# Convolutional block with pooling pyramid, depthwise tap stages and spatial self-attention

A Trainium2 kernel in raw Bass, and a series of changes to it. Each change is traced through the code, then its result is given.

Three phases run over eight images: `phase_a` normalises the input and makes a SiLU stem, `phase_b` builds three pooled levels in DRAM, and `phase_c` does the convolutions, the depthwise taps and the attention. `phase_c` is pipelined by image: `step(i, conv, attn, chained)` convolves image `i`, runs attention for image `i - 1` and starts the pooling chain of image `i + 1`, with a first step without attention and two closing steps. Each of the 16 depthwise stages of an image has a centre tap, counted once in `taps_centre`, and two outer taps on the vector engine (DVE), counted in `taps`. The tensor engine (PE) rotates through three PSUM slots, the scalar engine (ACT) applies activations, Pool forms low parts and box sums, and the sync engine loads and stores. In `phase_c`, named semaphores with a fixed count per image order the exchanges between engines.

## The inputs

The reference program's inputs, by name, type and shape:

~~~text
x: float32 [8, 256, 32, 32]
L0_conv_w_sta: float32 [128, 256, 1, 1]
L0_conv_b_sta: float32 [128]
L0_conv_w_cv1: float32 [256, 512, 1, 1]
L0_conv_b_cv1: float32 [256]
L0_conv_w_cv2: float32 [256, 512, 1, 1]
L0_conv_b_cv2: float32 [256]
L0_conv_w_cvend: float32 [256, 512, 1, 1]
L0_conv_b_cvend: float32 [256]
L0_conv_w_dwh: float32 [512, 1, 1, 3]
L0_conv_b_dwh: float32 [512]
L0_conv_w_dwv: float32 [512, 1, 3, 1]
L0_conv_b_dwv: float32 [512]
L0_conv_w_ddwh: float32 [512, 1, 1, 3]
L0_conv_b_ddwh: float32 [512]
L0_conv_w_ddwv: float32 [512, 1, 3, 1]
L0_conv_b_ddwv: float32 [512]
L0_conv_w_c1: float32 [512, 512, 1, 1]
L0_conv_b_c1: float32 [512]
L1_conv_w1: float32 [256, 256]
L1_conv_w2: float32 [256, 256]
~~~

## The kernel

This version passes the check below. Parts that the changes do not touch are left out, as marked.

~~~python
import concourse.bass as bass
from concourse import mybir
from contextlib import ExitStack
F32 = mybir.dt.float32
F32R = mybir.dt.float32r
ALU = mybir.AluOpType
ACT = mybir.ActivationFunctionType
AX = mybir.AxisListType.X
RMAX = bass.bass_isa.ReduceOp.max
P = 128
B = 8
C = 256
CT = C // P
H = W = 32
N = H * W
HALF = 512
C4 = 512
KT = C4 // P
LEVELS = 3
WP = W + 4
GROUP = C // 32
T_POOL = 0.9
K2 = 25
LOWEST = -3.4028235e38
STAGES = 4
COLUMNS = {"b_sta": 1, "b_cv1": CT, "b_cv2": CT, "b_cvend": CT, "b_c1": KT,
           "taps": STAGES * KT * 3, "b_taps": STAGES * KT}
SPLIT = {"w1": (CT, C), "w2": (CT, C), "cvend": (KT, C), "c1": (KT, C4), "cv2": (KT, C)}
EXP_LN, SILU = "natural_log_exp_and_others", "silu_and_others"
class Signal:
    def __init__(self, sem, per, credit=0):
        self.sem, self.per, self.credit = sem, per, credit
    def at(self, image, k):
        return image * self.per + k + self.credit
class Steps:
    def __init__(self, eng, counted, image, k=0):
        self.eng, self.counted, self.image, self.k = eng, counted, image, k
    def did(self, ins):
        self.k += 1
        ins.then_inc(self.counted.sem, 1)
    def wait(self):
        self.eng.wait_ge(self.counted.sem, self.counted.at(self.image, self.k))
MIX = 7
def wait(eng, sig, image, k):
    eng.wait_ge(sig.sem, sig.at(image, k))
def image2d(ap):
    return ap.rearrange("p (h w) -> p h w", w=W)
class Chain:
    def __init__(self, ctx, nc):
        def sb(name, shape):
            return ctx.enter_context(nc.sbuf_tensor(name, shape, F32))
        def counted(name, per):
            return Signal(ctx.enter_context(nc.semaphore("chain_" + name)), per)
# ... lines 54 to 68 left out
        self.borders = ctx.enter_context(nc.semaphore("chain_borders"))
        self.gate = ctx.enter_context(nc.semaphore("chain_gate"))
        self.n_borders = 2 + 2 * LEVELS + 1
    def inner(self, k):
        return self.wide[:, k, :, 2:2 + W]
# ... lines 74 to 81 left out
    def pad_first(self, act, i):
        wait(act, self.loaded, i, 16)
        self.nc.scalar.copy(self.inner(0), image2d(self.stem[:, :])).then_inc(self.padded.sem, 1)
        self.nc.scalar.copy(self.zero[:, :, 2:2 + W], image2d(self.stem[:, :])).then_inc(self.padded.sem, 1)
    def pad_next(self, act, i, level):
        wait(act, self.done, i, MIX * level)
        act.sem_inc(self.gate, 1)
        self.nc.scalar.copy(self.zero[:, :, 2:2 + W], self.inner(level)).then_inc(self.padded.sem, 1)
# ... lines 90 to 100 left out
    def box_sums_end(self, pool, i, level):
# ... lines 102 to 104 left out
        self.add(own, self.sum_b[:, :, :], self.sum_b[:, :, :], self.tall_sum[:, 4:H + 4])
    def add(self, own, out, in0, in1, first=False):
        if not first:
            own.wait()
# ... lines 109 to 141 left out
class Pooled:
    ORDER = (0, 2, 1, 3)
    def __init__(self, ctx, nc, levels, chain):
        self.nc, self.chain = nc, chain
        self.second = ctx.enter_context(nc.sbuf_tensor("pooled", [P, N], F32))
        self.shared = ctx.enter_context(nc.sbuf_tensor("q_all", [P, KT, N], F32R))
        self.other = None
        self.second_in = Signal(ctx.enter_context(nc.semaphore("pooled_second_in")), 16)
        self.others_in = Signal(ctx.enter_context(nc.semaphore("pooled_others_in")), 16)
        self.stored = [ctx.enter_context(nc.semaphore(f"stored{u}")) for u in range(2)]
        self.hi_done = Signal(ctx.enter_context(nc.semaphore("pooled_hi")), KT)
        self.lo_done = Signal(ctx.enter_context(nc.semaphore("pooled_lo")), KT)
# ... lines 154 to 156 left out
    def load_others(self, sp, i):
        sp.dma_start(self.shared[:, 2:4].bitcast(F32), self.levels[i, :, 1:LEVELS + 1:2]).then_inc(self.others_in.sem, 16)
    def hi(self, k):
        return {0: self.other[:, 2], 1: self.shared[:, 0], 2: self.other[:, 0], 3: self.shared[:, 1]}[k]
# ... lines 161 to 166 left out
    def split_hi(self, act, i, n):
        k = self.ORDER[n]
        if k:
            wait(act, self.second_in if k == 2 else self.others_in, i, 16)
        self.nc.scalar.copy(image2d(self.hi(k)), self.raw(k)).then_inc(self.hi_done.sem, 1)
    def split_lo(self, dve, i, n):
# ... lines 173 to 176 left out
def phase_a(nc, x, w, consts, keep, levels, rmc, box, chain, pooled):
    with ExitStack() as ctx:
        def sb(name, shape, dt=F32):
            return ctx.enter_context(nc.sbuf_tensor(name, shape, dt))
        def sem(name):
            return ctx.enter_context(nc.semaphore(name))
# ... lines 183 to 198 left out
        ps = ctx.enter_context(nc.psum_tensor("ps_a", [P, 2, N], F32))
        ps_mean = ctx.enter_context(nc.psum_tensor("ps_mean", [P, HALF], F32))
        ps_var = ctx.enter_context(nc.psum_tensor("ps_var", [P, HALF], F32))
# ... lines 202 to 226 left out
        def _(sp):
            for i in range(B):
                sp.dma_start(x_all[:, i], x_v[i]).then_inc(x_in[i], 16)
            sp.dma_start(box_raw[:, :], consts["box"]).then_inc(box_in, 16)
            sp.dma_start(keep["cv1"][:, :, :], rows("cv1")).then_inc(weights_in, 16)
            sp.wait_ge(xn_done, 3 * CT)
            for k in SPLIT:
                sp.dma_start(raw[k], rows(k)).then_inc(weights_in, 16)
            def store(n, u):
                sp.wait_ge(stem_done, n + 3)
                sp.dma_start(levels[n], stem[u][:, :]).then_inc(stored[u], 16)
            store(0, 0)
            store(1, 1)
            sp.wait_ge(stored[0], 16)
            sp.dma_start(chain.stem[:, :], levels[0]).then_inc(chain.loaded.sem, 16)
            with sp.Fori(1, B // 2) as pair:
                for u in range(2):
                    store(pair * 2 + u, u)
        @block.scalar
        def _(act):
            loads = [(keep["group"][:, :], consts["group"]), (w_sta[:, :, :], rows("sta")),
                     (keep["columns"][:, :], w["columns"]), (keep["ident"][:, :], consts["ident"])]
            for dst, src in loads:
                act.dma_start(dst, src).then_inc(sta_in, 16)
            nc.scalar.preload_act_table_set(SILU)
            act.wait_ge(sta_in, 16 * len(loads))
            act.sem_inc(stem_done, 2)
            def silu(n, u):
                act.wait_ge(sta_done, n + 3)
                if u is not n:
                    act.wait_ge(max_done, n - 1)
                nc.scalar.activation(stem[u][:, :], ps[:, u], ACT.Silu, bias=keep["b_sta"]).then_inc(stem_done, 1)
            silu(0, 0)
            silu(1, 1)
            act.wait_ge(weights_in, 16 * (1 + len(SPLIT)))
            for k in SPLIT:
                nc.scalar.copy(keep[k + "_hi"][:, :, :], raw[k]).then_inc(split_done, 1)
            act.wait_ge(chain.borders, chain.n_borders)
            chain.pad_first(act, 0)
            with act.Fori(1, B // 2) as pair:
                for u in range(2):
                    act.wait_ge(stored[u], pair * 16)
                    silu(pair * 2 + u, u)
        @block.tensor
        def _(pe):
            def statistics(g):
                pe.wait_ge(mv_done, (g + 1) * group * CT)
                nc.tensor.matmul(ps_mean[:, of_group(g)], keep["group"][:, :], mv[:, of_group(g), 0],
                                 start=True, stop=True).then_inc(mean_done, 1)
                pe.wait_ge(dev_done, 3 * (g + 1))
                nc.tensor.matmul(ps_var[:, of_group(g)], keep["group"][:, :], spread[:, of_group(g)],
                                 start=True, stop=True).then_inc(var_done, 1)
            def convolve(n, u):
                pe.wait_ge(xn_done, CT * n + CT)
                pe.wait_ge(stem_done, n + 1)
                for h in range(2):
                    for k in range(CT):
                        last = nc.tensor.matmul(ps[:, u, h * HALF:(h + 1) * HALF], w_sta[:, k, :],
                                                xn[:, u, k, h * HALF:(h + 1) * HALF], start=(k == 0), stop=(k == CT - 1))
                last.then_inc(sta_done, 1)
            pe.sem_inc(sta_done, 2)
            pe.wait_ge(stem_done, 2)
            statistics(0)
            for n in range(group - 1):
                convolve(n, n % 2)
            statistics(1)
            convolve(group - 1, (group - 1) % 2)
            with pe.Fori(group // 2, B // 2) as pair:
                for u in range(2):
                    convolve(pair * 2 + u, u)
        @block.gpsimd
        def _(pool):
            nc.gpsimd.memset(keep["minus_half"][:, :], -0.5).then_inc(rstd_done, 1)
            chain.set_sum_borders()
            pool.wait_ge(rstd_done, 1)
            def inverse_deviations(g):
                pool.wait_ge(eps_done, g + 1)
                nc.gpsimd.tensor_tensor(rstd[:, of_group(g)], spread[:, of_group(g)], keep["minus_half"][:, of_group(g)],
                                        ALU.pow).then_inc(rstd_done, 1)
            def low_parts(names):
                for k in names:
                    pool.wait_ge(split_done, list(SPLIT).index(k) + 1)
                    nc.gpsimd.tensor_tensor(keep[k + "_lo"][:, :, :], raw[k], keep[k + "_hi"][:, :, :].bitcast(F32),
                                            ALU.subtract).then_inc(low_done, 1)
            inverse_deviations(0)
            low_parts(("w1", "w2"))
            inverse_deviations(1)
            chain.box_sums_start(pool, 0, 0)
            low_parts(("cvend", "c1", "cv2"))
        @block.vector
        def _(dve):
# ... lines 318 to 323 left out
            def deviations(g):
# ... lines 325 to 332 left out
                dve.wait_ge(dev_done, 3 * g + 1)
                nc.vector.tensor_tensor(dev[:, part], dev[:, part], dev[:, part], ALU.mult).then_inc(dev_done, 1)
                dve.wait_ge(dev_done, 3 * g + 2)
                nc.vector.tensor_tensor(spread[:, part], dev[:, part], mv[:, part, 1], ALU.add).then_inc(dev_done, 1)
                dve.wait_ge(var_done, g + 1)
                nc.vector.tensor_scalar(spread[:, part], ps_var[:, part], 1e-5, None, ALU.add).then_inc(eps_done, 1)
            def shifts(g):
                part = of_group(g)
                dve.wait_ge(rstd_done, g + 2)
                nc.vector.scalar_tensor_tensor(shift[:, part], ps_mean[:, part], -1.0, rstd[:, part], ALU.mult, ALU.mult).then_inc(shift_done, 1)
                dve.wait_ge(shift_done, g + 1)
            def normalise(n):
                u = n % 2
                dve.wait_ge(sta_done, n + 1)
                for t in range(CT):
                    at = n * CT + t
                    nc.vector.tensor_scalar(xn[:, u, t], x_all[:, n, t], rstd[:, at:at + 1], shift[:, at:at + 1],
                                            ALU.mult, ALU.add).then_inc(xn_done, 1)
            def maximum(n):
                dve.wait_ge(stem_done, n + 3)
                nc.vector.reduce_max(rmc[:, n:n + 1], stem[n % 2][:, :], AX).then_inc(max_done, 1)
# ... lines 354 to 377 left out
def phase_b(nc, keep, levels, rmc, box, chain, pooled):
    with ExitStack() as ctx:
        def sb(name, shape, dt=F32):
            return ctx.enter_context(nc.sbuf_tensor(name, shape, dt))
        def sem(name):
            return ctx.enter_context(nc.semaphore("b_" + name))
# ... lines 384 to 397 left out
        ps_t = ctx.enter_context(nc.psum_tensor("ps_t", [P, 2, N], F32))
        ps_e = ctx.enter_context(nc.psum_tensor("ps_e", [P, N], F32))
        ps_ey = ctx.enter_context(nc.psum_tensor("ps_ey", [P, N], F32))
# ... lines 401 to 410 left out
        block = ctx.enter_context(nc.Block())
        def images(eng, head, step, tail, unroll_final=False):
            def level_of(level, final):
                def one(h, u, m=None):
# ... lines 415 to 431 left out
        def _(sp):
            def load(q, u):
                n = q * 2 + u
                sp.wait_ge(turned, n + 1)
                sp.wait_ge(stored[u], q * 16 + 16)
                sp.dma_start(y_in[:, u], levels[n]).then_inc(loaded[u], 16)
            def store(q, u):
                n = q * 2 + u
                sp.wait_ge(y_done, n + 3)
                sp.dma_start(levels[n + B], y_out[:, u]).then_inc(stored[u], 16)
            def head(level, final):
                for u in range(2):
                    load(level * (B // 2) + 1, u)
                if final:
                    pooled.load_second(sp, 0)
            def step(level, q, h, u, m, behind, ahead, final):
                if m is None or m < (B - 4 if final else B - 2):
                    load(q + 2, u)
                if final and m == 3:
                    sp.wait_ge(stored[0], 16 * ((B // 2) * LEVELS + 1))
                    pooled.load_others(sp, 0)
                if behind:
                    store(q - 1 + u, 1 - u)
            for u in range(2):
                load(0, u)
            images(sp, head, step, lambda level, q, final: store(q - 1, 1), unroll_final=True)
# ... lines 458 to 495 left out
            def step(level, q, h, u, m, behind, ahead, final):
                sum_e(q, u)
                if ahead == 2:
                    turn(q + 1, u)
                if behind:
                    sum_ey(q - 1 + u, 1 - u)
# ... lines 502 to 530 left out
            def step(level, q, h, u, m, behind, ahead, final):
                estimate(q, u)
                if ahead == 2:
                    exponent(q + 1, u)
                if ahead:
                    product_hi(q + u, 1 - u)
                if m == B - 3:
                    chain.average(act, 0, level)
                if m == B - 2 and not final:
                    chain.pad_next(act, 0, level + 1)
# ... lines 541 to 544 left out
        def _(pool):
            def e_low(q, u):
                pool.wait_ge(e_hi_done, q * 2 + u + 1)
                nc.gpsimd.tensor_tensor(e_lo[:, u], e[:, u], e_hi[:, u].bitcast(F32), ALU.subtract).then_inc(e_lo_done, 1)
            def product_low(q, u):
                pool.wait_ge(ey_hi_done, q * 2 + u + 1)
                nc.gpsimd.tensor_tensor(ey_lo[:, u], ey[:, u], ey_hi[:, u].bitcast(F32), ALU.subtract).then_inc(ey_lo_done, 1)
            def head(level, final):
                pool.wait_ge(tile_max_done, level + 1)
                pool.sem_inc(gate, 1)
                nc.gpsimd.partition_all_reduce(batch_max[:, :], tile_max[:, :], P, RMAX).then_inc(batch_max_done, 1)
                e_low(level * (B // 2), 0)
                e_low(level * (B // 2), 1)
                product_low(level * (B // 2), 0)
            def step(level, q, h, u, m, behind, ahead, final):
                if ahead == 2:
                    e_low(q + 1, u)
                if ahead:
                    product_low(q + u, 1 - u)
                if m == 0:
                    chain.box_sums_end(pool, 0, level)
                if m == B - 2 and not final:
                    chain.box_sums_start(pool, 0, level + 1)
            pool.sem_inc(ey_lo_done, 2)
            nc.gpsimd.memset(eps[:, :], 1e-6).then_inc(eps_set, 1)
            images(pool, head, step, lambda level, q, final: None)
        @block.vector
        def _(dve):
            def product(q, u):
                n = q * 2 + u
                dve.wait_ge(exp_done, n + 1)
                dve.wait_ge(ey_lo_done, n + 1)
                nc.vector.tensor_tensor(ey[:, u], ps_t[:, u], e[:, u], ALU.mult).then_inc(ey_done, 1)
            def residual(q, u):
                n = q * 2 + u
                dve.wait_ge(r_done, n * 2 + 2)
                dve.wait_ge(y_done, n + 1)
                nc.vector.scalar_tensor_tensor(newton[:, u], ps_e[:, :], 1e-6, r[:, u], ALU.add, ALU.mult).then_inc(newton_done, 1)
            def improve(q, u):
                n = q * 2 + u
                dve.wait_ge(newton_done, n * 2 + 3)
                nc.vector.scalar_tensor_tensor(newton[:, u], newton[:, u], 2.0, r[:, u], ALU.subtract, ALU.mult).then_inc(newton_done, 1)
            def divide(q, u):
                n = q * 2 + u
                dve.wait_ge(newton_done, n * 2 + 4)
                dve.wait_ge(sum_ey_done, n + 3)
                dve.wait_ge(stored[u], q * 16 + 16 * (B // 2))
                nc.vector.scalar_tensor_tensor(y_out[:, u], newton[:, u], -1.0, ps_ey[:, :], ALU.mult, ALU.mult).then_inc(y_done, 1)
            def maximum(q, h, u):
                dve.wait_ge(y_done, q * 2 + u + 3)
                nc.vector.reduce_max(rmc[:, bass.ds(h * 2 + u, 1)], y_out[:, u], AX).then_inc(col_max_done, 1)
# ... lines 596 to 600 left out
            def step(level, q, h, u, m, behind, ahead, final):
# ... lines 602 to 607 left out
                if m == 0:
                    chain.column_maxima(dve, 0, level)
                if behind and not final:
                    maximum(q - 1 + u, h - 1 + u, 1 - u)
                if m == B - 3:
                    chain.mixture(dve, 0, level)
            def tail(level, q, final):
                divide(q - 1, 1)
                if not final:
                    maximum(q - 1, B // 2 - 1, 1)
            dve.sem_inc(ey_done, 2)
# ... lines 619 to 622 left out
def kept_tensors(ctx, nc):
    shapes = {"ident": [P, P], "group": [P, P], "cv1": [P, KT, C],
              "columns": [P, sum(COLUMNS.values())], "minus_half": [P, B * CT]}
    keep = {k: ctx.enter_context(nc.sbuf_tensor("k_" + k, v, F32)) for k, v in shapes.items()}
    at = 0
    for k, n in COLUMNS.items():
        keep[k] = keep["columns"][:, at:at + n]
        at += n
    keep["taps"] = keep["taps"].rearrange("p (s t k) -> p s t k", s=STAGES, t=KT)
    keep["b_taps"] = keep["b_taps"].rearrange("p (s t) -> p s t", s=STAGES)
    for k, (tiles, cols) in SPLIT.items():
        for part in ("_hi", "_lo"):
            keep[k + part] = ctx.enter_context(nc.sbuf_tensor("k_" + k + part, [P, tiles, cols], F32R))
# ... lines 636 to 640 left out
    near_x = np.abs(np.arange(W)[:, None] - np.arange(W)[None, :]) <= 2
    near_r = np.abs(np.arange(P // W)[:, None] + 2 - np.arange(8)[None, :]) <= 2
    return {"ident": ident, "group": group, "box": np.kron(near_r, near_x).astype(np.float32)}
def columns(inputs):
    import numpy as np
    def tiles(a):
        return a.reshape(-1, P).T
    cols = [tiles(inputs["L0_conv_b_" + k]) for k in ("sta", "cv1", "cv2", "cvend", "c1")]
    names = ("dwh", "dwv", "ddwh", "ddwv")
    cols += [inputs["L0_conv_w_" + k].reshape(KT, P, 3).transpose(1, 0, 2).reshape(P, -1) for k in names]
    cols += [tiles(inputs["L0_conv_b_" + k]) for k in names]
    return np.ascontiguousarray(np.concatenate(cols, axis=1))
BEFORE, TILES = 7, N // P
ORDER = (2, 3, 0, 1)
def phase_c(nc, x, out, keep, levels, chain, pooled):
    with ExitStack() as ctx:
        def sb(name, shape, dt=F32):
            return ctx.enter_context(nc.sbuf_tensor(name, shape, dt))
        def signal(name, per, credit=0):
            return Signal(ctx.enter_context(nc.semaphore("c_" + name)), per, credit)
        y = sb("y", [P, KT, N])
        a = sb("a", [P, KT, N])
        x1 = sb("x1", [P, CT, N])
        f_all = sb("f_all", [P, KT, N], F32R)
        q_all = pooled.shared
# ... lines 666 to 685 left out
        slots = [ctx.enter_context(nc.psum_tensor(f"slot{n}", [P, N], F32)) for n in range(3)]
        ps_o = ctx.enter_context(nc.psum_tensor("ps_o", [P, HALF], F32))
        ps_ot = ctx.enter_context(nc.psum_tensor("ps_ot", [P, HALF], F32))
# ... lines 689 to 691 left out
        y_ready = signal("y_ready", KT)
        taps_centre = signal("taps_centre", KT * STAGES)
        taps = signal("taps", 2 * KT * STAGES)
        a_hi_done = signal("a_hi", KT)
        a_lo_done = signal("a_lo", KT)
# ... lines 697 to 725 left out
        stats_gate = ctx.enter_context(nc.semaphore("c_gate"))
        block = ctx.enter_context(nc.Block())
        x_v = x.rearrange("b (t p) h w -> b p t (h w)", p=P)
        out_v = out.rearrange("b (t p) h w -> b p t (h w)", p=P)
        def steps(eng, step):
            step(0, True, False, True)
            with eng.Fori(1, B - 1) as i:
                step(i, True, True, True)
            step(B - 1, True, True, False)
            step(B, False, True, False)
        def slot_uses(conv, attn):
            uses = [("cv", k) for k in range(2 * CT)] if conv else []
            if attn:
                uses += [("qv", k) for k in range(4)] + [("s", 0)]
                for t in range(TILES):
                    uses += [("s", t + 1)] * (t + 1 < TILES) + [("t", t)]
            return uses + ([("c1", k) for k in range(KT)] + [("ce", k) for k in range(CT)] if conv else [])
        def slot_plan(conv, attn):
            first = 1 if attn else 0
            return {use: slots[(first + n) % 3] for n, use in enumerate(slot_uses(conv, attn))}
        def schedule(attn):
            if attn:
                return [(c, s) for c in range(KT) for s in range(STAGES)]
            return [(0, 0), (0, 1), (1, 0), (0, 2), (1, 1), (0, 3), (1, 2), (2, 0),
                    (1, 3), (2, 1), (3, 0), (2, 2), (3, 1), (2, 3), (3, 2), (3, 3)]
        def stage(n, attn):
            c, s = schedule(attn)[n]
            if attn or c % 2 == 0:
                w0, w1 = chain.work_a[:, 0:N], chain.work_b[:, :]
            else:
                w0, w1 = x1[:, 0], x1[:, 1]
            c = ORDER[c]
            src, dst = ((y[:, c], w0), (w0, w1), (w1, w0), (w0, a[:, c]))[s]
            return c, s, src, dst
        def finished(c, s, attn):
            return 2 * schedule(attn).index((c, s)) + 2
        def wait_before(eng, i, n, attn):
            c, s = schedule(attn)[n]
            if s:
                wait(eng, taps, i, finished(c, s - 1, attn))
            else:
                wait(eng, y_ready, i, c + 1)
                if c > (0 if attn else 1):
                    wait(eng, taps, i, finished(c - (1 if attn else 2), STAGES - 1, attn))
        @block.sync
        def _(sp):
            def load_chain(i):
                sp.dma_start(chain.stem[:, :], levels[i]).then_inc(chain.loaded.sem, 16)
            def step(i, conv, attn, chained):
                if chained:
                    wait(sp, chain.padded, i, 2)
                    if attn:
                        wait(sp, turned, i - 2, TILES)
                    load_chain(i + 1)
                    wait(sp, pooled.lo_done, i, 2)
                    pooled.load_second(sp, i + 1)
                if attn:
                    wait(sp, result, i - 1, TILES)
                    sp.dma_start(out_v[i - 1], x1[:, :, :]).then_inc(stored.sem, 16)
                    wait(sp, stored, i - 1, 16)
                if conv and not attn:
                    wait(sp, taps, i, 2 * KT * STAGES)
                if conv:
                    sp.dma_start(x1[:, :, :], x_v[i]).then_inc(x_loaded.sem, 16)
                if chained:
                    wait(sp, c1, i, KT)
                    pooled.load_others(sp, i + 1)
            for u in range(2):
                sp.wait_ge(pooled.stored[u], 16 * (B // 2) * (LEVELS + 1))
            steps(sp, step)
        @block.gpsimd
        def _(pool):
            def inputs_lo(i, n):
                k = ORDER[n]
                wait(pool, a_hi_done, i, n + 1)
                nc.gpsimd.tensor_tensor(a_lo[:, k], a[:, k], a_hi[:, k].bitcast(F32), ALU.subtract).then_inc(a_lo_done.sem, 1)
            def box_sums(i, level):
                chain.box_sums_start(pool, i, level)
                chain.box_sums_end(pool, i, level)
            def step(i, conv, attn, chained):
                if attn:
                    wait(pool, norm, i - 1, 4)
                    nc.gpsimd.tensor_tensor(rstd[:, :], spread[:, :], keep["minus_half"][:, 0:CT], ALU.pow).then_inc(rstd_done.sem, 1)
                if attn and conv:
                    for t in range(CT):
                        wait(pool, f_hi_done, i - 1, t + 1)
                        nc.gpsimd.tensor_tensor(f_lo[:, t], a[:, t], f_hi[:, t].bitcast(F32), ALU.subtract).then_inc(f_lo_done.sem, 1)
                if chained:
                    wait(pool, chain.done, i, MIX * LEVELS)
                if chained and attn:
                    box_sums(i + 1, 0)
                if conv:
                    for n in range(KT):
                        inputs_lo(i, n)
                        if not attn and n == 0:
                            chain.box_sums_start(pool, i + 1, 0)
                        if not attn and n == 1:
                            chain.box_sums_end(pool, i + 1, 0)
                if chained:
                    box_sums(i + 1, 1)
                    box_sums(i + 1, 2)
            steps(pool, step)
        @block.tensor
        def _(pe):
            def released(use, i, own):
                kind, k = use
                image = i if own else i - 1
                return {"cv": (y_ready, image, k + 1), "c1": (gated, image, k + 1), "ce": (ended, image, k + 1),
                        "qv": (qv_lo, i - 1, k + 1), "s": (prob_done, i - 1, k + 1), "t": (pt_lo_done, i - 1, k + 1)}[kind]
            def step(i, conv, attn, chained):
                uses, slots_of = slot_uses(conv, attn), slot_plan(conv, attn)
                def claim(kind, k):
# ... lines 838 to 842 left out
                    return slots_of[kind, k]
                def cv1(m, between=None):
                    slot = claim("cv", CT + m)
                    for h in range(2):
                        for k in range(KT):
                            if m == 0 and h == 0 and k:
                                wait(pe, chain.done, i, MIX * k)
                            rows = chain.wide[:, k, h * (H // 2):(h + 1) * (H // 2), 2:2 + W]
                            last = nc.tensor.matmul(slot[:, h * HALF:(h + 1) * HALF], keep["cv1"][:, k, cols(m)], rows,
# ... lines 852 to 878 left out
                def c1_alone():
                    ms = range(KT - 1)
                    slot = [claim("c1", m) for m in ms]
                    for n, k in enumerate(ORDER):
                        for part, (name, inputs, done) in enumerate((("c1_hi", a_hi, a_hi_done), ("c1_lo", a_hi, a_hi_done),
                                                                     ("c1_hi", a_lo, a_lo_done))):
                            wait(pe, done, i, n + 1)
                            for m in ms:
                                for h in range(2):
# ... lines 888 to 936 left out
                if conv:
                    cv2(0)
                    cv2(1)
                    wait(pe, chain.padded, i, 1)
                    cv1(0, between=means if attn else None)
                elif attn:
                    means()
# ... lines 944 to 947 left out
                if attn:
# ... lines 949 to 965 left out
                    for t in range(TILES):
                        if t + 1 < TILES:
                            score(t + 1)
                        if t > 1:
                            turn_back(t - 2)
                        if t and t + 1 < TILES:
                            mix(t - 1)
                        turn(t)
# ... lines 974 to 977 left out
                if conv:
                    if not attn:
                        c1_alone()
                    for m in range(0 if attn else KT - 1, KT):
                        product_split("c1", m, "c1", tiles_of(a_hi), tiles_of(a_lo), c1, ORDER, when(a_hi_done), when(a_lo_done))
                    for m in range(CT):
                        product_split("ce", m, "cvend", tiles_of(y_hi), tiles_of(y_lo), cvend, range(KT), when(y_hi_done), when(y_lo_done))
            pe.sem_inc(turned.sem, TILES)
            steps(pe, step)
        @block.scalar
        def _(act):
            def step(i, conv, attn, chained):
                def silu_cv(k):
                    c = ORDER[k]
                    wait(act, cv, i, k + 1)
                    bias = keep["b_cv1"][:, c:c + 1] if c < CT else keep["b_cv2"][:, c - CT:c - CT + 1]
                    nc.scalar.activation(y[:, c], slots_of["cv", k][:, :], ACT.Silu, bias=bias).then_inc(y_ready.sem, 1)
                def centre_tap(n):
                    c, s, src, dst = stage(n, attn)
                    wait_before(act, i, n, attn)
                    if attn and n == 2 * STAGES + 3:
                        wait(act, f_lo_done, i - 1, CT)
                    nc.scalar.activation(dst, src, ACT.Identity, scale=keep["taps"][:, s, c, 1:2],
                                         bias=keep["b_taps"][:, s, c:c + 1]).then_inc(taps_centre.sem, 1)
                def exponent(t):
                    wait(act, maxed, i - 1, t + 1)
                    if t:
                        wait(act, turned, i - 1, t)
                    elif chained:
                        wait(act, chain.padded, i + 1, 2)
                    nc.scalar.activation(prob[:, :], slots_of["s", t][:, :], ACT.Exp, bias=minus_max[:, t:t + 1],
                                         accum_out=row_sum[:, t:t + 1]).then_inc(prob_done.sem, 1)
                def turned_hi(t):
                    wait(act, turned, i - 1, t + 1)
                    nc.scalar.copy(pt_hi[:, t % 2], slots_of["t", t][:, :]).then_inc(pt_hi_done.sem, 1)
                def inputs_hi(n):
                    wait(act, taps, i, finished(n, STAGES - 1, attn))
                    nc.scalar.copy(a_hi[:, ORDER[n]], a[:, ORDER[n]]).then_inc(a_hi_done.sem, 1)
                def gated_hi(m):
# ... lines 1017 to 1021 left out
                    nc.scalar.activation(mixed[:, t % 2], ps_o[:, 0:C], ACT.Copy, scale=row_inv[:, t:t + 1]).then_inc(mixed_done.sem, 1)
                slots_of = slot_plan(conv, attn)
                if conv and not attn:
                    for n, (c, s) in enumerate(schedule(attn)):
                        if s == 0:
                            silu_cv(c)
                        centre_tap(n)
                        if (c, s) == (KT - 1, 0):
                            chain.pad_first(act, i + 1)
                        if s == STAGES - 1 and c:
                            inputs_hi(c - 1)
                elif conv:
                    silu_cv(0)
                    silu_cv(1)
                if attn:
                    for t in range(CT):
                        wait(act, norm, i - 1, 6)
                        nc.scalar.activation(a[:, t], x1[:, t], ACT.Identity, scale=rstd[:, t:t + 1],
                                             bias=shift[:, t:t + 1]).then_inc(f_done.sem, 1)
                        wait(act, f_done, i - 1, t + 1)
                        nc.scalar.copy(f_hi[:, t], a[:, t]).then_inc(f_hi_done.sem, 1)
                if conv and attn:
                    silu_cv(2)
                    silu_cv(3)
                if attn:
                    for k in range(4):
                        wait(act, qv, i - 1, k + 1)
                        src = slots_of["qv", k][:, :]
                        if k < 2:
                            nc.scalar.activation(q_hi[:, k], src, ACT.Copy, scale=C ** -0.5).then_inc(qv_hi.sem, 1)
                        else:
                            nc.scalar.copy(v_all[:, k - 2], src).then_inc(qv_hi.sem, 1)
                if chained and attn:
                    wait(act, cv, i, 2 * CT)
                    chain.pad_first(act, i + 1)
                if attn:
                    if conv:
                        centre_tap(BEFORE)
                    for t in range(TILES):
                        if t > 1:
                            scale_mixed(t - 2)
                        if t:
                            turned_hi(t - 1)
                        exponent(t)
                        if t == TILES - 1:
                            turned_hi(t)
                        if conv and BEFORE + t + 1 < KT * STAGES:
                            centre_tap(BEFORE + t + 1)
                    if conv:
                        inputs_hi(0)
# ... lines 1072 to 1093 left out
                if conv:
                    for m in range(CT):
                        wait(act, cvend, i, m + 1)
                        nc.scalar.activation(a[:, m], slots_of["ce", m][:, :], ACT.Silu, bias=keep["b_cvend"][:, m:m + 1]).then_inc(ended.sem, 1)
                        if chained and m == 0:
                            pooled.split_hi(act, i + 1, 2)
                            pooled.split_hi(act, i + 1, 3)
                if chained:
                    chain.average(act, i + 1, LEVELS - 1)
            for n in range(KT):
                pooled.split_hi(act, 0, n)
            steps(act, step)
        @block.vector
        def _(dve):
            def step(i, conv, attn, chained):
                def outer_taps(n):
                    c, s, src, dst = stage(n, attn)
                    if attn and n < BEFORE:
                        wait_before(dve, i, n, attn)
                        nc.vector.tensor_scalar(dst, src, keep["taps"][:, s, c, 1:2], keep["b_taps"][:, s, c:c + 1],
                                                ALU.mult, ALU.add).then_inc(taps_centre.sem, 1)
                    wait(dve, taps_centre, i, n + 1)
                    src, dst = image2d(src), image2d(dst)
                    d = 1 if s < 2 else 2
                    for k, tap in ((0, 0), (1, 2)):
                        if tap == 0:
                            far, near = slice(d, W), slice(0, W - d)
                        else:
                            far, near = slice(0, W - d), slice(d, W)
                        o, u = (dst[:, :, far], src[:, :, near]) if s % 2 == 0 else (dst[:, far], src[:, near])
                        if k:
                            wait(dve, taps, i, 2 * n + 1)
                        nc.vector.scalar_tensor_tensor(o, u, keep["taps"][:, s, c, tap:tap + 1], o, ALU.mult, ALU.add).then_inc(taps.sem, 1)
                def turned_lo(t):
                    wait(dve, pt_hi_done, i - 1, t + 1)
                    nc.vector.tensor_tensor(pt_lo[:, t % 2], slots_of["t", t][:, :], pt_hi[:, t % 2].bitcast(F32),
                                            ALU.subtract).then_inc(pt_lo_done.sem, 1)
                def maximum(t):
                    wait(dve, scores, i - 1, t + 1)
                    nc.vector.tensor_reduce(minus_max[:, t:t + 1], slots_of["s", t][:, :], AX, ALU.max, negate=True).then_inc(maxed.sem, 1)
# ... lines 1134 to 1136 left out
                def add_attention(t):
                    wait(dve, back, i - 1, t + 1)
                    part = x1[:, :, t * P:(t + 1) * P]
                    nc.vector.tensor_tensor(part, ps_ot[:, 0:C].rearrange("p (d n) -> p d n", d=CT), part, ALU.add).then_inc(result.sem, 1)
                def gate(m):
                    wait(dve, c1, i, m + 1)
                    nc.vector.scalar_tensor_tensor(y[:, m], slots_of["c1", m][:, :], keep["b_c1"][:, m:m + 1], y[:, m],
                                                   ALU.add, ALU.mult).then_inc(gated.sem, 1)
                def gated_lo(m):
                    wait(dve, y_hi_done, i, m + 1)
                    nc.vector.tensor_tensor(y_lo[:, m], y[:, m], y_hi[:, m].bitcast(F32), ALU.subtract).then_inc(y_lo_done.sem, 1)
                def add_l0(m):
                    wait(dve, x_loaded, i, 16)
                    wait(dve, ended, i, m + 1)
                    nc.vector.tensor_tensor(x1[:, m], a[:, m], x1[:, m], ALU.add).then_inc(added.sem, 1)
                    wait(dve, added, i, m + 1)
                    for h in range(2):
                        nc.vector.bn_stats(stats[:, m, h, :], x1[:, m, h * HALF:(h + 1) * HALF]).then_inc(bn.sem, 1)
                slots_of = slot_plan(conv, attn)
                before = iter(range(BEFORE if attn else KT * STAGES))
                if attn:
                    small = Steps(dve, norm, i - 1)
                    wait(dve, group_mean, i - 1, 1)
                    small.did(nc.vector.tensor_tensor(dev[:, :], mv[:, :, 0], ps_o[:, 0:CT], ALU.subtract))
                    small.wait()
                    small.did(nc.vector.tensor_tensor(dev[:, :], dev[:, :], dev[:, :], ALU.mult))
                    small.wait()
                    small.did(nc.vector.tensor_tensor(spread[:, :], dev[:, :], mv[:, :, 1], ALU.add))
                if conv:
                    outer_taps(next(before))
                if attn:
                    wait(dve, group_var, i - 1, 1)
                    small.did(nc.vector.tensor_scalar(spread[:, :], ps_ot[:, 0:CT], 1e-5, None, ALU.add))
                    small.did(nc.vector.tensor_scalar(gmean[:, :], ps_o[:, 0:CT], -1.0, None, ALU.mult))
                    small.wait()
                    wait(dve, rstd_done, i - 1, 1)
                    small.did(nc.vector.tensor_tensor(shift[:, :], gmean[:, :], rstd[:, :], ALU.mult))
                if conv:
                    outer_taps(next(before))
                if not conv:
                    for t in range(CT):
                        wait(dve, f_hi_done, i - 1, t + 1)
                        nc.vector.tensor_tensor(f_lo[:, t], a[:, t], f_hi[:, t].bitcast(F32), ALU.subtract).then_inc(f_lo_done.sem, 1)
                if conv:
                    for n in before:
                        outer_taps(n)
                        if attn and n == BEFORE - 2:
                            break
                if attn:
                    for k in range(4):
                        if conv and k == 2:
                            outer_taps(next(before))
                        wait(dve, qv_hi, i - 1, k + 1)
                        src = slots_of["qv", k][:, :]
                        if k < 2:
                            nc.vector.scalar_tensor_tensor(q_lo[:, k], src, C ** -0.5, q_hi[:, k].bitcast(F32),
                                                           ALU.mult, ALU.subtract).then_inc(qv_lo.sem, 1)
                        else:
                            nc.vector.tensor_tensor(v_all[:, CT + k - 2], src, v_all[:, k - 2].bitcast(F32),
                                                    ALU.subtract).then_inc(qv_lo.sem, 1)
                    maximum(0)
                    for t in range(TILES):
                        if t:
                            turned_lo(t - 1)
                        if conv:
                            outer_taps(BEFORE + t)
                        if t + 1 < TILES:
                            maximum(t + 1)
                        invert(t)
                        if t > 1:
                            add_attention(t - 2)
                    turned_lo(TILES - 1)
                    for n in range(BEFORE + TILES, KT * STAGES if conv else 0):
                        outer_taps(n)
                if chained:
                    wait(dve, taps, i, 2 * KT * STAGES)
                    chain.row_maxima(dve, i + 1, 0)
                if attn:
# ... lines 1215 to 1259 left out
def program(nc, x, w, consts, levels, out):
    with ExitStack() as ctx:
# ... lines 1262 to 1264 left out
        with ExitStack() as stem_and_levels:
            box = stem_and_levels.enter_context(nc.sbuf_tensor("box", [P, 8 * W], F32R))
            rmc = stem_and_levels.enter_context(nc.sbuf_tensor("rmc", [P, B], F32))
# ... lines 1268 to 1270 left out
def kernel(**inputs):
# ... lines 1272 to 1282 left out
    aps = {k: nc.dram_tensor("in_" + k, v.shape, F32, kind="ExternalInput").ap() for k, v in arrays.items()}
    levels = nc.dram_tensor("levels", ((LEVELS + 1) * B, P, N), F32, kind="Internal").ap()
    out = nc.dram_tensor("out", (B, C, H, W), F32, kind="ExternalOutput").ap()
# ... lines 1286 to 1292 left out
~~~

## The check

Each version is built for the chip and then run in the instruction-level simulator with its race detector on. The run must end, and the outputs must be finite and agree with the reference within bounds. A version can fail by a data race (a PSUM bank conflict among them), a semaphore race, a deadlock, NaN or inf, wrong values, a read of memory that it has not written, or a refusal by the build. The simulator fills memory that was never written with NaN and refuses most reads of bytes that still belong to an earlier tile.

## Change 1, to the kernel above

~~~diff
--- before.py
+++ after.py
@@ -783,8 +783,6 @@
                     wait(sp, result, i - 1, TILES)
                     sp.dma_start(out_v[i - 1], x1[:, :, :]).then_inc(stored.sem, 16)
                     wait(sp, stored, i - 1, 16)
-                if conv and not attn:
-                    wait(sp, taps, i, 2 * KT * STAGES)
                 if conv:
                     sp.dma_start(x1[:, :, :], x_v[i]).then_inc(x_loaded.sem, 16)
                 if chained:
@@ -1051,6 +1049,8 @@
                             nc.scalar.activation(q_hi[:, k], src, ACT.Copy, scale=C ** -0.5).then_inc(qv_hi.sem, 1)
                         else:
                             nc.scalar.copy(v_all[:, k - 2], src).then_inc(qv_hi.sem, 1)
+                        if conv and k == 1 and BEFORE == 8:
+                            centre_tap(7)
                 if chained and attn:
                     wait(act, cv, i, 2 * CT)
                     chain.pad_first(act, i + 1)
~~~

The change drops the sync engine's wait on `taps` ahead of the `x1` load in the first `step`, and adds a scalar-engine `centre_tap(7)` guarded by `BEFORE == 8`. Two things are to be checked: whether no stage of the first image still uses `x1` once that load may write it, and whether each `centre_tap` index is still issued once and in order.

In step 0 `attn` is false, and `schedule(attn)` holds `(1, 0)` at index 2. In `stage` an odd `c` takes `w0, w1 = x1[:, 0], x1[:, 1]`, so `centre_tap(2)` on ACT writes `x1[:, 0]`. Its `wait_before` gives only `wait(eng, y_ready, i, c + 1)`, a count of 2, because `c > 1` is false. In the same step the sync engine passes its waits on `chain.padded` and `pooled.lo_done`, then issues `sp.dma_start(x1[:, :, :], x_v[i])`. The removed line held that load until all 32 counts of `taps` had come. Now the load and the stage both write `x1`, and `centre_tap` waits on no count of `x_loaded`.

`BEFORE` is 7, so `BEFORE == 8` is false while the program is built and the added call emits nothing. DVE makes centre taps 0 to 6 inside `outer_taps`, `centre_tap(BEFORE)` is 7, and `BEFORE + t + 1` gives 8 to 15, each once.

The indices hold, but two unordered writers meet in `x1`: tap intermediates can replace the image that `add_l0` needs, or the image can replace them.

Verdict: it fails with a data race.

Result: the version failed with a data race.

~~~text
RaceCondition: Single-core race (core 0)
WRITE(x1) without proper synchronization with prior op WRITE(x1) that updates c_x_loaded to 16, but this WRITE only waited on c_x_loaded >= 0. The prior op is SDMA packets on HWDGE queue of SP (qSPDynamicHW) engines 0,1,2,3,4,5,6,7,8,9,10,11,12,13,14,15 (#76 on engine 0).
Prior Instruction I-2471 :  SP DMACopy out=[dt.float32@x1_set:[[2048, 128], [1024, 2], [1, 1024]]] in=[dt.float32@in_x_set:[[1024, 128], [131072, 2], [1, 1024]]] queue=qSPDynamicHW mode=Copy oob_is_err=True cce_op=AluOpType.bypass single_packet=False ant_dge_precooked=True  update:S[c_x_loaded]+=16
[cut]
~~~

## Change 2, to the kernel above

~~~diff
--- before.py
+++ after.py
@@ -745,17 +745,14 @@
             return {use: slots[(first + n) % 3] for n, use in enumerate(slot_uses(conv, attn))}
         def schedule(attn):
             if attn:
-                return [(c, s) for c in range(KT) for s in range(STAGES)]
+                return [(c + u, s) for c in range(0, KT, 2) for s in range(STAGES) for u in range(2)]
             return [(0, 0), (0, 1), (1, 0), (0, 2), (1, 1), (0, 3), (1, 2), (2, 0),
                     (1, 3), (2, 1), (3, 0), (2, 2), (3, 1), (2, 3), (3, 2), (3, 3)]
         def stage(n, attn):
             c, s = schedule(attn)[n]
-            if attn or c % 2 == 0:
-                w0, w1 = chain.work_a[:, 0:N], chain.work_b[:, :]
-            else:
-                w0, w1 = x1[:, 0], x1[:, 1]
+            between = chain.work_b[:, :] if c % 2 else chain.work_a[:, 0:N]
             c = ORDER[c]
-            src, dst = ((y[:, c], w0), (w0, w1), (w1, w0), (w0, a[:, c]))[s]
+            src, dst = ((y[:, c], between), (between, a[:, c]), (a[:, c], between), (between, a[:, c]))[s]
             return c, s, src, dst
         def finished(c, s, attn):
             return 2 * schedule(attn).index((c, s)) + 2
@@ -765,8 +762,10 @@
                 wait(eng, taps, i, finished(c, s - 1, attn))
             else:
                 wait(eng, y_ready, i, c + 1)
-                if c > (0 if attn else 1):
-                    wait(eng, taps, i, finished(c - (1 if attn else 2), STAGES - 1, attn))
+                if c > 1:
+                    wait(eng, taps, i, finished(c - 2, STAGES - 1, attn))
+                else:
+                    wait(eng, chain.done, i, MIX * LEVELS)
         @block.sync
         def _(sp):
             def load_chain(i):
@@ -783,8 +782,6 @@
                     wait(sp, result, i - 1, TILES)
                     sp.dma_start(out_v[i - 1], x1[:, :, :]).then_inc(stored.sem, 16)
                     wait(sp, stored, i - 1, 16)
-                if conv and not attn:
-                    wait(sp, taps, i, 2 * KT * STAGES)
                 if conv:
                     sp.dma_start(x1[:, :, :], x_v[i]).then_inc(x_loaded.sem, 16)
                 if chained:
@@ -995,7 +992,7 @@
                 def centre_tap(n):
                     c, s, src, dst = stage(n, attn)
                     wait_before(act, i, n, attn)
-                    if attn and n == 2 * STAGES + 3:
+                    if attn and schedule(attn)[n] == (2, 1):
                         wait(act, f_lo_done, i - 1, CT)
                     nc.scalar.activation(dst, src, ACT.Identity, scale=keep["taps"][:, s, c, 1:2],
                                          bias=keep["b_taps"][:, s, c:c + 1]).then_inc(taps_centre.sem, 1)
@@ -1031,8 +1028,10 @@
                         if s == STAGES - 1 and c:
                             inputs_hi(c - 1)
                 elif conv:
-                    silu_cv(0)
-                    silu_cv(1)
+                    for n in range(CT):
+                        silu_cv(n)
+                    for n in range(3):
+                        centre_tap(n)
                 if attn:
                     for t in range(CT):
                         wait(act, norm, i - 1, 6)
@@ -1040,9 +1039,13 @@
                                              bias=shift[:, t:t + 1]).then_inc(f_done.sem, 1)
                         wait(act, f_done, i - 1, t + 1)
                         nc.scalar.copy(f_hi[:, t], a[:, t]).then_inc(f_hi_done.sem, 1)
+                        if conv:
+                            centre_tap(3 + t)
                 if conv and attn:
                     silu_cv(2)
+                    centre_tap(5)
                     silu_cv(3)
+                    centre_tap(6)
                 if attn:
                     for k in range(4):
                         wait(act, qv, i - 1, k + 1)
@@ -1051,6 +1054,8 @@
                             nc.scalar.activation(q_hi[:, k], src, ACT.Copy, scale=C ** -0.5).then_inc(qv_hi.sem, 1)
                         else:
                             nc.scalar.copy(v_all[:, k - 2], src).then_inc(qv_hi.sem, 1)
+                        if conv and k == 1 and BEFORE == 8:
+                            centre_tap(7)
                 if chained and attn:
                     wait(act, cv, i, 2 * CT)
                     chain.pad_first(act, i + 1)
@@ -1108,10 +1113,6 @@
             def step(i, conv, attn, chained):
                 def outer_taps(n):
                     c, s, src, dst = stage(n, attn)
-                    if attn and n < BEFORE:
-                        wait_before(dve, i, n, attn)
-                        nc.vector.tensor_scalar(dst, src, keep["taps"][:, s, c, 1:2], keep["b_taps"][:, s, c:c + 1],
-                                                ALU.mult, ALU.add).then_inc(taps_centre.sem, 1)
                     wait(dve, taps_centre, i, n + 1)
                     src, dst = image2d(src), image2d(dst)
                     d = 1 if s < 2 else 2
~~~

The change interleaves channel tiles in pairs, moves stage intermediates into `work_a`, `work_b` and `a`, gives every centre tap to the scalar engine, and revises the waits. Two things are to be checked: whether `work_a`, `work_b` and `a` have no pending earlier access when `centre_tap` writes them, and whether `centre_tap` and `outer_taps` cover every index once in an order free of circular waits.

Stages `(0, 0)` and `(1, 0)` write `work_a` and `work_b` first, behind `wait(eng, chain.done, i, MIX * LEVELS)`, 21 counts whose chain runs one step ahead. `(2, 0)` and `(3, 0)` await `finished(c - 2, STAGES - 1, attn)`, and `wait(dve, taps, i, 2 * KT * STAGES)` holds back the next chain. `ORDER` sends `c` 0 and 1 to `a[:, 2]` and `a[:, 3]`, whose old Pool reads fed c1, ahead of the `cvend` that ACT awaited in the previous step. `(2, 1)` first writes `a[:, 0]`, behind both `f_lo_done` counts. No stage names `x1`.

With `BEFORE` 7, ACT issues centre taps 0 to 6, then 7, then 8 to 15. DVE issues outer taps 0, 1, 2 to 5, 6 at `k == 2`, 7 to 14 in the tile loop, and 15. In the paired schedule centre tap `n` awaits outer taps `n - 2` and none later. Tap 7 needs 5, which precedes DVE's first `qv_hi` wait; tap `8 + t` needs `6 + t`, issued before DVE's tile `t`. In step 0 both engines walk one list, and each awaited stage stands earlier in it.

Verdict: it passes the check.

Result: the version passed the check.

## Change 3, on top of change 2

This one passes the check and is taken as given; some later changes start from it.

~~~diff
--- before.py
+++ after.py
@@ -782,6 +782,8 @@
                     wait(sp, result, i - 1, TILES)
                     sp.dma_start(out_v[i - 1], x1[:, :, :]).then_inc(stored.sem, 16)
                     wait(sp, stored, i - 1, 16)
+                if conv and not attn:
+                    wait(sp, taps, i, 2 * KT * STAGES)
                 if conv:
                     sp.dma_start(x1[:, :, :], x_v[i]).then_inc(x_loaded.sem, 16)
                 if chained:
@@ -992,7 +994,7 @@
                 def centre_tap(n):
                     c, s, src, dst = stage(n, attn)
                     wait_before(act, i, n, attn)
-                    if attn and schedule(attn)[n] == (2, 1):
+                    if attn and n == 2 * STAGES + 3:
                         wait(act, f_lo_done, i - 1, CT)
                     nc.scalar.activation(dst, src, ACT.Identity, scale=keep["taps"][:, s, c, 1:2],
                                          bias=keep["b_taps"][:, s, c:c + 1]).then_inc(taps_centre.sem, 1)
@@ -1181,7 +1183,7 @@
                 if conv:
                     for n in before:
                         outer_taps(n)
-                        if attn and n == BEFORE - 2:
+                        if attn and n == 5:
                             break
                 if attn:
                     for k in range(4):
@@ -1196,6 +1198,8 @@
                             nc.vector.tensor_tensor(v_all[:, CT + k - 2], src, v_all[:, k - 2].bitcast(F32),
                                                     ALU.subtract).then_inc(qv_lo.sem, 1)
                     maximum(0)
+                    if conv and BEFORE == 8:
+                        outer_taps(7)
                     for t in range(TILES):
                         if t:
                             turned_lo(t - 1)
~~~

## Change 4, on top of change 3

~~~diff
--- before.py
+++ after.py
@@ -650,7 +650,7 @@
     cols += [inputs["L0_conv_w_" + k].reshape(KT, P, 3).transpose(1, 0, 2).reshape(P, -1) for k in names]
     cols += [tiles(inputs["L0_conv_b_" + k]) for k in names]
     return np.ascontiguousarray(np.concatenate(cols, axis=1))
-BEFORE, TILES = 7, N // P
+BEFORE, TILES = 8, N // P
 ORDER = (2, 3, 0, 1)
 def phase_c(nc, x, out, keep, levels, chain, pooled):
     with ExitStack() as ctx:
@@ -745,7 +745,7 @@
             return {use: slots[(first + n) % 3] for n, use in enumerate(slot_uses(conv, attn))}
         def schedule(attn):
             if attn:
-                return [(c + u, s) for c in range(0, KT, 2) for s in range(STAGES) for u in range(2)]
+                return [(c, s) for c in range(KT) for s in range(STAGES)]
             return [(0, 0), (0, 1), (1, 0), (0, 2), (1, 1), (0, 3), (1, 2), (2, 0),
                     (1, 3), (2, 1), (3, 0), (2, 2), (3, 1), (2, 3), (3, 2), (3, 3)]
         def stage(n, attn):
@@ -782,8 +782,6 @@
                     wait(sp, result, i - 1, TILES)
                     sp.dma_start(out_v[i - 1], x1[:, :, :]).then_inc(stored.sem, 16)
                     wait(sp, stored, i - 1, 16)
-                if conv and not attn:
-                    wait(sp, taps, i, 2 * KT * STAGES)
                 if conv:
                     sp.dma_start(x1[:, :, :], x_v[i]).then_inc(x_loaded.sem, 16)
                 if chained:
@@ -994,7 +992,7 @@
                 def centre_tap(n):
                     c, s, src, dst = stage(n, attn)
                     wait_before(act, i, n, attn)
-                    if attn and n == 2 * STAGES + 3:
+                    if attn and schedule(attn)[n] == (2, 1):
                         wait(act, f_lo_done, i - 1, CT)
                     nc.scalar.activation(dst, src, ACT.Identity, scale=keep["taps"][:, s, c, 1:2],
                                          bias=keep["b_taps"][:, s, c:c + 1]).then_inc(taps_centre.sem, 1)
~~~

The change sets `BEFORE` to 8, makes the attention schedule sequential by channel tile, drops the sync engine's `taps` wait, and places the `f_lo_done` wait at `(2, 1)`. Two things are to be checked: whether every `centre_tap` wait is met by an `outer_taps` that the vector engine can already reach, and whether each index up to `KT * STAGES` is issued once on both engines.

With the sequential schedule a stage with `s` above 0 at index `n` awaits outer taps `n - 1`. Centre tap 2 needs `taps` 4, from outer taps 1, which DVE issues after its six `norm` operations and centre tap 1. Tap 4 is `(1, 0)` and needs only `y_ready` and `chain.done`. Tap 7 needs count 14, from outer taps 6, which DVE issues at `k == 2` after `qv_hi` 2; ACT calls `centre_tap(7)` at `k == 1`, with that copy already issued. Tap 8 is `(2, 0)` and needs `finished(0, 3)`, count 8. In tile `t`, tap `9 + t` needs at most outer taps `8 + t`, issued in DVE's tile `t` after `turned_lo(t - 1)`, whose `turned_hi` ACT has already issued.

ACT issues 0 to 2, 3 and 4 beside the normalised tiles, 5, 6, 7, `centre_tap(BEFORE)` as 8, then 9 to 15; 16 fails the bound. DVE issues 0, 1, 2 to 5, 6, the guarded 7, then `BEFORE + t` from 8 to 15, and the closing range is empty.

No stage names `x1`, so the dropped wait guarded nothing, and `(2, 1)`, index 9, now awaits `f_lo_done` before its write to `a[:, 0]`.

Verdict: it passes the check.

Result: the version passed the check.

## Change 5, on top of change 3

~~~diff
--- before.py
+++ after.py
@@ -782,8 +782,6 @@
                     wait(sp, result, i - 1, TILES)
                     sp.dma_start(out_v[i - 1], x1[:, :, :]).then_inc(stored.sem, 16)
                     wait(sp, stored, i - 1, 16)
-                if conv and not attn:
-                    wait(sp, taps, i, 2 * KT * STAGES)
                 if conv:
                     sp.dma_start(x1[:, :, :], x_v[i]).then_inc(x_loaded.sem, 16)
                 if chained:
@@ -994,7 +992,7 @@
                 def centre_tap(n):
                     c, s, src, dst = stage(n, attn)
                     wait_before(act, i, n, attn)
-                    if attn and n == 2 * STAGES + 3:
+                    if attn and schedule(attn)[n] == (2, 1):
                         wait(act, f_lo_done, i - 1, CT)
                     nc.scalar.activation(dst, src, ACT.Identity, scale=keep["taps"][:, s, c, 1:2],
                                          bias=keep["b_taps"][:, s, c:c + 1]).then_inc(taps_centre.sem, 1)
~~~

The change removes the sync engine's first-step `taps` wait before the `x1` load and moves the scalar engine's `f_lo_done` wait to stage `(2, 1)`. Two things are to be checked: whether no stage of the first image reads or writes `x1`, and whether the `f_lo_done` wait precedes the first stage write to `a[:, 0]` and `a[:, 1]`.

In step 0 `centre_tap` and `outer_taps` both take their operands from `stage`. There `between` is `chain.work_b[:, :]` or `chain.work_a[:, 0:N]`, and the four pairs name only `y[:, c]`, `between` and `a[:, c]`. So all 16 stages of the first image leave `x1` alone. The sync engine's load is the write that `add_l0` expects, and `add_l0` passes `wait(dve, x_loaded, i, 16)` before it reads `x1`. The removed wait for 32 counts of `taps` ordered no pair of accesses to `x1`.

In an attention step index 10 is `(2, 1)` and index 11 is `(3, 1)`. `ORDER` is `(2, 3, 0, 1)`, so these write `a[:, 0]` and `a[:, 1]`; indices 0 to 7 belong to `c` 0 and 1 and, within `a`, write at most `a[:, 2]` and `a[:, 3]`. At index 10 ACT awaits `CT`, 2, counts of `f_lo_done`, one for each Pool subtraction. Those subtractions wait for `f_hi_done` copies that ACT issued before centre tap 5. The Trainium skill's page "PSUM — Partial Sum Buffer" gives ScalarE a strict FIFO queue, so index 11 stands behind the same wait.

Verdict: it passes the check.

Result: the version passed the check.

## Change 6, on top of change 2

~~~diff
--- before.py
+++ after.py
@@ -764,8 +764,6 @@
                 wait(eng, y_ready, i, c + 1)
                 if c > 1:
                     wait(eng, taps, i, finished(c - 2, STAGES - 1, attn))
-                else:
-                    wait(eng, chain.done, i, MIX * LEVELS)
         @block.sync
         def _(sp):
             def load_chain(i):
@@ -1181,7 +1179,7 @@
                 if conv:
                     for n in before:
                         outer_taps(n)
-                        if attn and n == BEFORE - 2:
+                        if attn and n == 5:
                             break
                 if attn:
                     for k in range(4):
@@ -1196,6 +1194,8 @@
                             nc.vector.tensor_tensor(v_all[:, CT + k - 2], src, v_all[:, k - 2].bitcast(F32),
                                                     ALU.subtract).then_inc(qv_lo.sem, 1)
                     maximum(0)
+                    if conv and BEFORE == 8:
+                        outer_taps(7)
                     for t in range(TILES):
                         if t:
                             turned_lo(t - 1)
~~~

The change removes the `chain.done` wait from `wait_before`, writes the `outer_taps` break as `n == 5`, and adds an `outer_taps(7)` guarded by `BEFORE == 8`. Two things are to be checked: whether the chain's accesses to `work_a` and `work_b` are ordered before the first two `centre_tap` writes, and whether `outer_taps` still runs once for every index.

`work_a` and `work_b` belong to `chain`, and DVE runs the chain of image `i` in step `i - 1`, from `chain.row_maxima(dve, i + 1, 0)` on. `wait(dve, taps, i, 2 * KT * STAGES)` keeps that chain behind the stages before it. In step `i` the next user is ACT's `centre_tap(0)`, stage `(0, 0)`, which writes `work_a`. Its `wait_before` now holds only `wait(eng, y_ready, i, c + 1)`, a count of 1. That count comes from `silu_cv(0)`, which takes `ORDER[0]`, 2, and the bias `b_cv2`: the product `cv2(0)`. PE calls `cv2(0)` and `cv2(1)` ahead of `cv1(0)`, and its waits `wait(pe, chain.done, i, MIX * k)` stand inside `cv1`. So `y_ready` 1 does not wait for all of the chain's 21 counts.

`BEFORE` is 7, so `n == 5` equals `BEFORE - 2` and the guard `BEFORE == 8` emits nothing; DVE still issues 0 to 15 once each.

In step 1 ACT can write `work_a` while DVE's late chain operations for image 1 still read it. `centre_tap(1)` has the same gap on `work_b`, but stands later on ACT's queue.

Verdict: it fails with a data race.

Result: the version failed with a data race.

~~~text
RaceCondition: Single-core race (core 0)
WRITE(work_a) without proper synchronization with prior op READ(work_a) which is DVE instruction #296, but this WRITE is only synchronized with DVE instructions through #291.
Prior Instruction I-5907 : DVE TensorTensor wait:S[chain_done]>=39 out=[dt.float32@work_b_set:[[1024, 128], [1, 1024]]] in=[dt.float32@work_a_set:[[1088, 128], [1, 1024]], dt.float32@work_a_set+64:[[1088, 128], [1, 1024]]] op=AluOpType.max  update:S[chain_done]++1
Current Instruction I-5252 : ACT Activation wait:S[c_y_ready]>=R[Activation_tmp_5243] out=[dt.float32@work_a_set:[[1088, 128], [1, 1024]]] in=[dt.float32@y_set+2048:[[4096, 128], [1, 1024]], dt.float32@k_columns_set+61:[[75, 128], [1, 1]], dt.float32@k_columns_set+18:[[75, 128], [1, 1]], 0] func=ActivationFunctionType.Identity  update:S[c_taps_centre]++1
~~~

## Change 7, on top of change 3

~~~diff
--- before.py
+++ after.py
@@ -650,7 +650,7 @@
     cols += [inputs["L0_conv_w_" + k].reshape(KT, P, 3).transpose(1, 0, 2).reshape(P, -1) for k in names]
     cols += [tiles(inputs["L0_conv_b_" + k]) for k in names]
     return np.ascontiguousarray(np.concatenate(cols, axis=1))
-BEFORE, TILES = 7, N // P
+BEFORE, TILES = 8, N // P
 ORDER = (2, 3, 0, 1)
 def phase_c(nc, x, out, keep, levels, chain, pooled):
     with ExitStack() as ctx:
@@ -782,8 +782,6 @@
                     wait(sp, result, i - 1, TILES)
                     sp.dma_start(out_v[i - 1], x1[:, :, :]).then_inc(stored.sem, 16)
                     wait(sp, stored, i - 1, 16)
-                if conv and not attn:
-                    wait(sp, taps, i, 2 * KT * STAGES)
                 if conv:
                     sp.dma_start(x1[:, :, :], x_v[i]).then_inc(x_loaded.sem, 16)
                 if chained:
@@ -994,7 +992,7 @@
                 def centre_tap(n):
                     c, s, src, dst = stage(n, attn)
                     wait_before(act, i, n, attn)
-                    if attn and n == 2 * STAGES + 3:
+                    if attn and schedule(attn)[n] == (2, 1):
                         wait(act, f_lo_done, i - 1, CT)
                     nc.scalar.activation(dst, src, ACT.Identity, scale=keep["taps"][:, s, c, 1:2],
                                          bias=keep["b_taps"][:, s, c:c + 1]).then_inc(taps_centre.sem, 1)
~~~

The change sets `BEFORE` to 8 under the paired schedule, drops the sync engine's first-step `taps` wait, and places the `f_lo_done` wait at `(2, 1)`. Two things are to be checked: whether `centre_tap` and `outer_taps` each cover every index once without a circular wait around index 7, and whether `x1` and `a[:, 0]` have no pending access when they are overwritten.

`BEFORE` is 8, so both guards emit. ACT issues centre taps 0 to 6, then 7 after the `k == 1` copy, `centre_tap(BEFORE)` as 8, and 9 to 15 in tiles 0 to 6. DVE issues outer taps 0, 1, 2 to 5, 6 at `k == 2`, 7 after `maximum(0)`, and 8 to 15 over eight tiles. Index 7 is `(1, 3)`: its centre tap needs `finished(1, 2)`, count 12, from outer taps 5, which DVE issues before its first `qv_hi` wait. Outer taps 7 then find centre tap 7 already issued. Tap 8 needs count 14, from outer taps 6, and tap 9 needs 16, from outer taps 7, which stand ahead of DVE's tile loop. Tap `9 + t` needs `7 + t`, so no circle closes.

`stage` names only `y`, `a`, `work_a` and `work_b`, so the first load of `x1` meets no stage. Later loads follow `result`, the store and `stored`. `a[:, 0]` is first rewritten at index 10, `(2, 1)`. Pool's reads are covered by two `f_lo_done` counts, and so is ACT's own earlier `f_hi` copy, since Pool's subtractions wait for `f_hi_done`.

Verdict: it passes the check.

Result: the version passed the check.

## Change 8, on top of change 2

~~~diff
--- before.py
+++ after.py
@@ -1054,8 +1054,6 @@
                             nc.scalar.activation(q_hi[:, k], src, ACT.Copy, scale=C ** -0.5).then_inc(qv_hi.sem, 1)
                         else:
                             nc.scalar.copy(v_all[:, k - 2], src).then_inc(qv_hi.sem, 1)
-                        if conv and k == 1 and BEFORE == 8:
-                            centre_tap(7)
                 if chained and attn:
                     wait(act, cv, i, 2 * CT)
                     chain.pad_first(act, i + 1)
@@ -1113,6 +1111,10 @@
             def step(i, conv, attn, chained):
                 def outer_taps(n):
                     c, s, src, dst = stage(n, attn)
+                    if attn and n < BEFORE:
+                        wait_before(dve, i, n, attn)
+                        nc.vector.tensor_scalar(dst, src, keep["taps"][:, s, c, 1:2], keep["b_taps"][:, s, c:c + 1],
+                                                ALU.mult, ALU.add).then_inc(taps_centre.sem, 1)
                     wait(dve, taps_centre, i, n + 1)
                     src, dst = image2d(src), image2d(dst)
                     d = 1 if s < 2 else 2
~~~

The change removes the guarded scalar-engine `centre_tap(7)` and puts back the vector-engine centre tap in `outer_taps` for attention stages with `n < BEFORE`. Two things are to be checked: whether exactly one engine writes the centre tap of each such stage, and whether `taps_centre` reaches `n + 1` for an image only once stage `n` has its centre value in `dst`.

In an attention step ACT calls `centre_tap` for 0 to 6 before its `qv` loop, and `centre_tap(BEFORE)` for 7; the removed call stood under `BEFORE == 8` and emitted nothing with `BEFORE` at 7. The block put back in `outer_taps` runs for `n < BEFORE`, again 0 to 6. So each of these seven stages has two writers, ACT's `activation` and DVE's `tensor_scalar`, with the same `src` and `dst`. At `n` 0 both write `chain.work_a[:, 0:N]`. Both pass `wait_before`: `y_ready` 1 and `chain.done` 21. Those put each behind `silu_cv(0)` and the chain, and neither behind the other.

`taps_centre` is declared with `KT * STAGES`, 16, per image, but such a step now adds 23. DVE's `wait(dve, taps_centre, i, n + 1)` follows its own `tensor_scalar`, and one count from either engine meets it. Two counts at `n` 0 also satisfy the wait for `n` 1.

Step 0 has no attention, so stage 0 of step 1 is the first to break: two unordered writes to `work_a`, where ACT's can land after outer taps have been added and erase them.

Verdict: it fails with a data race.

Result: the version failed with a data race.

~~~text
RaceCondition: Single-core race (core 0)
WRITE(work_a) without proper synchronization with prior op WRITE(work_a) which is Activation instruction #195, but this WRITE is only synchronized with Activation instructions through #193.
Prior Instruction I-5259 : ACT Activation wait:S[chain_done]>=R[Activation_tmp_5256] out=[dt.float32@work_a_set:[[1088, 128], [1, 1024]]] in=[dt.float32@y_set+2048:[[4096, 128], [1, 1024]], dt.float32@k_columns_set+61:[[75, 128], [1, 1]], dt.float32@k_columns_set+18:[[75, 128], [1, 1]], 0] func=ActivationFunctionType.Identity  update:S[c_taps_centre]++1
[cut]
~~~
